# Layer-1 weight and image-context loads interleaved with the first batch's head loads on the sync queue, and a reordered tensor-engine step in layer 0

A Trainium2 kernel in raw Bass, reviewed for correctness before it was run.

## The reference

~~~python
import numpy as np
import jax
import jax.numpy as jnp
def _softmax(x, axis=-1):
    return jax.nn.softmax(x, axis=axis)
def _gelu(x):
    return jax.nn.gelu(x, approximate=True)
def _silu(x):
    return jax.nn.silu(x)
def _sigmoid(x):
    return jax.nn.sigmoid(x)
def _layernorm(x, axis=-1, eps=1e-05):
    m = jnp.mean(x, axis=axis, keepdims=True)
    v = jnp.var(x, axis=axis, keepdims=True)
    return (x - m) / jnp.sqrt(v + eps)
def _scatter_add(tgt, idx, src, axis=0):
    return tgt.at[idx].add(src)
def _segment_sum(src, seg, n):
    return jax.ops.segment_sum(src, seg, n)
kernel_name = 'mk_xattn_seq_d2_seqx_r4_e4fad8'
def setup_inputs(seed: int=0):
    np.random.seed(seed)
    _w = jnp.asarray
    def _rec_inputs():
        import jax
        import jax.numpy as jnp
        _rk = jax.random.key(seed)
        x = -0.0001108 + 0.9999 * jax.random.normal(jax.random.fold_in(_rk, 1), (4, 512, 320), jnp.float32)
        _lenS = 512 - jax.random.randint(jax.random.fold_in(_rk, 7), (4,), 0, max(1, 512 // 4) + 1, jnp.int32)
        _lenS2 = 512 - jax.random.randint(jax.random.fold_in(_rk, 8), (4,), 0, max(1, 512 // 4) + 1, jnp.int32)
        _ctx_2048P = jax.random.normal(jax.random.fold_in(_rk, 11), (4, 16, 512), jnp.float32)
        _ctx_2048c = jax.random.dirichlet(jax.random.fold_in(_rk, 511), 0.3 * jnp.ones((16,), jnp.float32), (4, 512))
        _ctx_2048t = jnp.einsum('bsk,bkd->bsd', _ctx_2048c, _ctx_2048P)
        _ctx_2048t = _ctx_2048t * jax.lax.rsqrt(jnp.mean(jnp.square(_ctx_2048t)) + 1e-12) * 0.953939
        ctx_2048 = -0.000395056 + 1.00006 * (_ctx_2048t + 0.3 * jax.random.normal(jax.random.fold_in(_rk, 611), (4, 512, 512), jnp.float32))
        fside_S_0 = jax.random.uniform(jax.random.fold_in(_rk, 12), (512,), jnp.float32, 0.0, 0.999706)
        return (x, ctx_2048, fside_S_0)
    x, ctx_2048, fside_S_0 = _rec_inputs()
    def _L0_xattn_setup():
        import jax, jax.numpy as jnp
        import numpy as np
        NUM_HEADS = 20
        TEXT_LEN = 77
        IP_SCALE = 1.0
        def _attend(q, k, v, sm_scale):
            scores = jnp.einsum('bhsd,bhld->bhsl', q, k) * sm_scale
            probs = jax.nn.softmax(scores, axis=-1)
            return jnp.einsum('bhsl,bhld->bhsd', probs, v)
        def _split_heads(x, h):
            b, s, c = x.shape
            return x.reshape(b, s, h, c // h).transpose(0, 2, 1, 3)
        def _merge_heads(x):
            b, h, s, d = x.shape
            return x.transpose(0, 2, 1, 3).reshape(b, s, h * d)
        key = jax.random.key(seed)
        ks = jax.random.split(key, 8)
        B, S, C, CC, L = (8, 1024, 320, 512, TEXT_LEN + 4)
        sd_q = 1.0 / np.sqrt(C)
        sd_kv = 1.0 / np.sqrt(CC)
        return {'hidden_states': jax.random.normal(ks[0], (B, S, C), jnp.float32), 'encoder_hidden_states': jax.random.normal(ks[1], (B, L, CC), jnp.float32), 'Wq': jax.random.normal(ks[2], (C, C), jnp.float32) * sd_q, 'Wk': jax.random.normal(ks[3], (C, CC), jnp.float32) * sd_kv, 'Wv': jax.random.normal(ks[4], (C, CC), jnp.float32) * sd_kv, 'Wk_ip': jax.random.normal(ks[5], (C, CC), jnp.float32) * sd_kv, 'Wv_ip': jax.random.normal(ks[6], (C, CC), jnp.float32) * sd_kv, 'Wo': jax.random.normal(ks[7], (C, C), jnp.float32) * sd_q, 'bo': jnp.zeros((C,), jnp.float32)}
    _L0_xattn_all = _L0_xattn_setup()
    _L0_xattn_in = {k: v for k, v in _L0_xattn_all.items() if k in ('Wq', 'Wk', 'Wv', 'Wk_ip', 'Wv_ip', 'Wo', 'bo')}
    del _L0_xattn_all
    def _L1_xattn_setup():
        import jax, jax.numpy as jnp
        import numpy as np
        HEADS = 20
        NUM_TOKENS = 4
        IP_SCALE = 1.0
        SEM_SCALE = 0.5
        RESCALE = 1.0
        EPS = 1e-12
        def _l2norm(x, axis=-1):
            n = jnp.sqrt(jnp.sum(x * x, axis=axis, keepdims=True))
            return x / jnp.maximum(n, EPS)
        key = jax.random.key(seed)
        ks = jax.random.split(key, 10)
        B, S, C = (2, 256, 320)
        T, E = (81, 512)
        inp = {'hidden_states': jax.random.normal(ks[0], (B, S, C), jnp.float32), 'encoder_hidden_states': jax.random.normal(ks[1], (B, T, E), jnp.float32), 'spatial_mask': jax.random.uniform(ks[2], (S,), jnp.float32), 'W_q': jax.random.normal(ks[3], (C, C), jnp.float32) * C ** (-0.5), 'W_k': jax.random.normal(ks[4], (E, C), jnp.float32) * E ** (-0.5), 'W_v': jax.random.normal(ks[5], (E, C), jnp.float32) * E ** (-0.5), 'W_k_ip': jax.random.normal(ks[6], (E, C), jnp.float32) * E ** (-0.5), 'W_v_ip': jax.random.normal(ks[7], (E, C), jnp.float32) * E ** (-0.5), 'W_out': jax.random.normal(ks[8], (C, C), jnp.float32) * C ** (-0.5), 'b_out': jnp.zeros((C,), jnp.float32)}
        return inp
    _L1_xattn_all = _L1_xattn_setup()
    _L1_xattn_in = {k: v for k, v in _L1_xattn_all.items() if k in ('W_q', 'W_k', 'W_v', 'W_k_ip', 'W_v_ip', 'W_out', 'b_out')}
    del _L1_xattn_all
    return {'x': x, 'ctx_2048': ctx_2048, 'fside_S_0': fside_S_0, 'L0_xattn_Wq': _L0_xattn_in['Wq'], 'L0_xattn_Wk': _L0_xattn_in['Wk'], 'L0_xattn_Wv': _L0_xattn_in['Wv'], 'L0_xattn_Wk_ip': _L0_xattn_in['Wk_ip'], 'L0_xattn_Wv_ip': _L0_xattn_in['Wv_ip'], 'L0_xattn_Wo': _L0_xattn_in['Wo'], 'L0_xattn_bo': _L0_xattn_in['bo'], 'L1_xattn_W_q': _L1_xattn_in['W_q'], 'L1_xattn_W_k': _L1_xattn_in['W_k'], 'L1_xattn_W_v': _L1_xattn_in['W_v'], 'L1_xattn_W_k_ip': _L1_xattn_in['W_k_ip'], 'L1_xattn_W_v_ip': _L1_xattn_in['W_v_ip'], 'L1_xattn_W_out': _L1_xattn_in['W_out'], 'L1_xattn_b_out': _L1_xattn_in['b_out']}
def reference(x, ctx_2048, fside_S_0, L0_xattn_Wq, L0_xattn_Wk, L0_xattn_Wv, L0_xattn_Wk_ip, L0_xattn_Wv_ip, L0_xattn_Wo, L0_xattn_bo, L1_xattn_W_q, L1_xattn_W_k, L1_xattn_W_v, L1_xattn_W_k_ip, L1_xattn_W_v_ip, L1_xattn_W_out, L1_xattn_b_out):
    import jax
    import jax.numpy as jnp
    def _L0_xattn_ref(hidden_states, encoder_hidden_states, Wq, Wk, Wv, Wk_ip, Wv_ip, Wo, bo):
        import jax, jax.numpy as jnp
        import numpy as np
        NUM_HEADS = 20
        TEXT_LEN = 77
        IP_SCALE = 1.0
        def _attend(q, k, v, sm_scale):
            scores = jnp.einsum('bhsd,bhld->bhsl', q, k) * sm_scale
            probs = jax.nn.softmax(scores, axis=-1)
            return jnp.einsum('bhsl,bhld->bhsd', probs, v)
        def _split_heads(x, h):
            b, s, c = x.shape
            return x.reshape(b, s, h, c // h).transpose(0, 2, 1, 3)
        def _merge_heads(x):
            b, h, s, d = x.shape
            return x.transpose(0, 2, 1, 3).reshape(b, s, h * d)
        residual = hidden_states
        B, S, C = hidden_states.shape
        H = NUM_HEADS
        D = C // H
        sm_scale = 1.0 / jnp.sqrt(jnp.asarray(D, hidden_states.dtype))
        text = encoder_hidden_states[:, :TEXT_LEN, :]
        ip = encoder_hidden_states[:, TEXT_LEN:, :]
        q = _split_heads(hidden_states @ Wq.T, H)
        k = _split_heads(text @ Wk.T, H)
        v = _split_heads(text @ Wv.T, H)
        out_text = _merge_heads(_attend(q, k, v, sm_scale))
        k_ip = _split_heads(ip @ Wk_ip.T, H)
        v_ip = _split_heads(ip @ Wv_ip.T, H)
        out_ip = _merge_heads(_attend(q, k_ip, v_ip, sm_scale))
        out = out_text + IP_SCALE * out_ip
        out = out @ Wo.T + bo
        return out + residual
    def _L1_xattn_ref(hidden_states, encoder_hidden_states, spatial_mask, W_q, W_k, W_v, W_k_ip, W_v_ip, W_out, b_out):
        import jax, jax.numpy as jnp
        import numpy as np
        HEADS = 20
        NUM_TOKENS = 4
        IP_SCALE = 1.0
        SEM_SCALE = 0.5
        RESCALE = 1.0
        EPS = 1e-12
        def _l2norm(x, axis=-1):
            n = jnp.sqrt(jnp.sum(x * x, axis=axis, keepdims=True))
            return x / jnp.maximum(n, EPS)
        B, S, C = hidden_states.shape
        H = HEADS
        Dh = C // H
        attn_scale = Dh ** (-0.5)
        residual = hidden_states
        text_ehs = encoder_hidden_states[:, :-NUM_TOKENS]
        ip_ehs = encoder_hidden_states[:, -NUM_TOKENS:]
        def heads(x):
            return x.reshape(B, -1, H, Dh).transpose(0, 2, 1, 3)
        q = heads(hidden_states @ W_q)
        k_t = heads(text_ehs @ W_k)
        v_t = heads(text_ehs @ W_v)
        scores_t = jnp.einsum('bhsd,bhtd->bhst', q, k_t) * attn_scale
        probs_t = jax.nn.softmax(scores_t, axis=-1)
        text_out = jnp.einsum('bhst,bhtd->bhsd', probs_t, v_t)
        text_out = text_out.transpose(0, 2, 1, 3).reshape(B, S, C)
        k_ip = heads(ip_ehs @ W_k_ip)
        v_ip = heads(ip_ehs @ W_v_ip)
        attn_scores = jnp.einsum('bhsd,bhnd->bhsn', q, k_ip) * attn_scale
        qsem = jnp.einsum('bhst,bte->bhse', probs_t, text_ehs)
        qsem = _l2norm(qsem)
        ip_n = _l2norm(ip_ehs)
        sem = jnp.einsum('bhse,bne->bhsn', qsem, ip_n)
        sem = jax.lax.stop_gradient(sem)
        fused = attn_scores + SEM_SCALE * sem
        probs_ip = jax.nn.softmax(fused, axis=-1)
        probs_ip = probs_ip * spatial_mask[None, None, :, None]
        ip_out = jnp.einsum('bhsn,bhnd->bhsd', probs_ip, v_ip)
        ip_out = ip_out.transpose(0, 2, 1, 3).reshape(B, S, C)
        out = text_out + IP_SCALE * ip_out
        out = out @ W_out + b_out
        out = out + residual
        return out / RESCALE
    x = _L0_xattn_ref(x, ctx_2048, L0_xattn_Wq, L0_xattn_Wk, L0_xattn_Wv, L0_xattn_Wk_ip, L0_xattn_Wv_ip, L0_xattn_Wo, L0_xattn_bo)
    x = _L1_xattn_ref(x, ctx_2048, fside_S_0, L1_xattn_W_q, L1_xattn_W_k, L1_xattn_W_v, L1_xattn_W_k_ip, L1_xattn_W_v_ip, L1_xattn_W_out, L1_xattn_b_out)
    return x
_drawn_inputs = setup_inputs
def setup_inputs(seed=0):
    import zlib
    import numpy as np
    out = dict(_drawn_inputs(seed))
    spreads = {'L0_xattn_bo': (0.0, 0.1), 'L1_xattn_b_out': (0.0, 0.1)}
    factors = {}
    for name, (base, spread) in spreads.items():
        noise = np.random.default_rng([zlib.crc32(name.encode()), seed]).standard_normal(out[name].shape)
        drawn = base * np.exp(spread * noise) if base else spread * noise
        out[name] = jnp.asarray(drawn.astype(out[name].dtype))
    for name, factor in factors.items():
        out[name] = (out[name] * factor).astype(out[name].dtype)
    return out
~~~

## The kernel before

This version passed the check below.

Parts that the change does not touch are left out, as marked.

~~~python
from contextlib import ExitStack
import concourse.bass as bass
from concourse import mybir
ACT = mybir.ActivationFunctionType
ALU = mybir.AluOpType
AX = mybir.AxisListType
F32 = mybir.dt.float32
F32R = mybir.dt.float32r
P = 128
BATCH, S, C, E, T = 4, 512, 320, 512, 512
HEADS, D = 20, 16
TEXT0 = 77
IPN = 4
IPS = BATCH * IPN
TEXT1 = T - IPN
SCALE = float(D) ** -0.5
SEM_SCALE = 0.5
EPS = 1e-12
SC = S // P
TB = T // P
EB = E // P
CB = [P, P, C - 2 * P]
CBN = len(CB)
C2 = 2 * P
KEYS1 = 2
BLOCKS = {"k0": CBN, "q0": CBN, "k1": KEYS1, "q1": CBN}
ROWS = {(name, m): P if (name, m) == ("k0", CBN - 1) else CB[m] for name in BLOCKS for m in range(BLOCKS[name])}
PART = D
SCORE_ROWS = 3 * PART
FULL_ROWS = 2 * SCORE_ROWS
SHIFT_ROW = FULL_ROWS
SHIFT_ROWS = 2
ALL_ROWS = SHIFT_ROW + SHIFT_ROWS
SLOTS = 4
TURNS = HEADS // SLOTS
SLOT_LOADS = 16
SHIFTS = (SHIFT_ROWS * 16, SHIFT_ROWS * SC * 16)
ROW_PARTS = {"q": (0, 0, 1), "k": (0, 1, 0)}
ROW_TARGETS = {"q": ((0, 1), (2,)), "k": ((0, 2), (1,))}
STORES = {"k0": (CBN + 1) * 2 * 16, "q0": CBN * 2 * 16, "k1": KEYS1 * 2 * 16, "q1": CBN * 2 * 16}
FIRST_LOADS = 2 * 3 * 16
HEAD_LOADS = (TURNS - 1) * SLOT_LOADS
V0W = 2 * (D + 1)
V0S = 2 * V0W
GA = T - P
GV = GA + D
GW = GV + D
GN = TEXT1 - P
OUT1 = 24
A1, V1, NA, NB = 0, IPN, IPN + D, IPN + D + 1
HO = IPN + 2 * D
SZW = IPN + 1
NEXT = (
# ... lines 54 to 57 left out
JOBS = (
# ... lines 59 to 68 left out
LATE = [("g", i) for i in range(TB)] + [("v1", t) for t in range(TB)]
BETWEEN = [("v0t", 0)] + [("v0i", t) for t in range(TB)] + [("tr1", m) for m in range(CBN)] + [("y", m) for m in range(CBN)]
JOB = {(name, m): k for k, (name, m, _) in enumerate(JOBS)}
FIRST_NEXT = JOB["k0", 0]
FREED_BY = [e for _, _, e in JOBS]
BEFORE = {e: [x for _, _, x in NEXT].count(e) for e in "AD"}
PER_B = {e: FREED_BY.count(e) for e in "AD"}
HIGHS1 = [(name, m) for name in ("k1", "q1") for m in range(BLOCKS[name])]
HIGHS = HIGHS1 + [(name, m) for m in range(CBN) for name in ("k0", "q0")]
FIRST = "first"
RING = 4
RING_NEXT = {("k0", 0): 2, ("q0", 0): 3, ("k0", 1): 0, ("q0", 1): 1, ("k0", 2): 2, ("q0", 2): 3}
RING_BEFORE = {("k0", 2): ("k0", 0), ("q0", 2): ("q0", 0)}
WEIGHTS = 16 * (4 + 6 + 2 * CBN + 1)
CREDIT = 8
CREDIT1 = 2 * CREDIT
def build(nc, xT, ctxT, ctx_ipT, mask, wkt, wq0, wk0, wv0, wki0, wvi0, wo0, bo0, wq1, wk1, wv1, wki1, wvi1, wo1, bo1, outT):
    with ExitStack() as ctx:
        def sb(name, shape, dt=F32):
            return ctx.enter_context(nc.sbuf_tensor(name, shape, dt))
        def sem(name):
            return ctx.enter_context(nc.semaphore(name))
        scratch_of = [nc.dram_tensor(f"parts{l}", [3, TURNS, D, SLOTS, 2, S], F32, kind="Internal").ap() for l in range(2)]
        scratch = {f"{n}{l}": scratch_of[l][:, :, :, :, i, :] for l in range(2) for i, n in enumerate("qk")}
        vip_dram = nc.dram_tensor("vip_rows", [IPS, C], F32, kind="Internal").ap()
        w_small = {n: sb(f"w_{n}", [P, CBN, C]) for n in ("q0", "o0", "q1", "o1")}
        width = {"k0": C2 + P, "ki0": C2 + P, "k1": C2, "ki1": C2}
        w_big = {n: sb(f"w_{n}", [P, EB, width.get(n, C)]) for n in ("k0", "v0", "ki0", "vi0", "k1", "v1", "ki1", "vi1")}
        w_kt = sb("w_kt", [P, EB, P])
        bias_o = [sb(f"bias_o{l}", [P, CBN]) for l in range(2)]
# ... lines 99 to 141 left out
        root = sb("root", [P, nd + IPN])
        ctx_ip = root[:, 0:EB * IPS].rearrange("p (e i) -> p e i", e=EB)
        ip_norm2 = sb("ip_norm2", [P, IPS])
        rip = sb("rip", [P, IPN])
# ... lines 146 to 150 left out
        parts = {n: halves[n[0]] for n in scratch}
        parts["q1"] = [x_sb[:, :, :].bitcast(F32R),
                       out_all[:, 0:CBN * S].rearrange("p (k s) -> p k s", k=CBN).bitcast(F32R)]
        ps_s = ctx.enter_context(nc.psum_tensor("ps_s", [P, 2, 512], F32))
        ps_t = ctx.enter_context(nc.psum_tensor("ps_t", [P, 2, 512], F32))
        ps_w = [ctx.enter_context(nc.psum_tensor(f"ps_w{i}", [P, 512], F32)) for i in range(2)]
        ps_b = ctx.enter_context(nc.psum_tensor("ps_b", [P, 512], F32))
        ps_m = ctx.enter_context(nc.psum_tensor("ps_m", [P, 512], F32))
# ... lines 159 to 162 left out
        weights0_in = {n: sem(f"weights0_in_{n}") for n in ("k", "rest", "q", "v")}
        weights_in = sem("weights_in")
        filled, built = sem("filled"), sem("built")
        ident_r_in = sem("ident_r_in")
# ... lines 167 to 171 left out
        high_in = sem("high_in")
        ctx_ip_in, ip_sq_in = sem("ctx_ip_in"), sem("ip_sq_in")
        ip_done, ip_in = sem("ip_done"), sem("ip_in")
        image_done, image_in = sem("image_done"), sem("image_in")
# ... lines 176 to 211 left out
        def jobs_done(b, k):
            if b is FIRST:
                return k - FIRST_NEXT
            return len(JOBS) * b + k + (0 if left_out(b, k) else len(NEXT))
        def freed_value(b, e, k):
            if b is FIRST:
                return CREDIT + FREED_BY[FIRST_NEXT:k].count(e)
            return PER_B[e] * b + CREDIT + FREED_BY[:k].count(e) + (0 if left_out(b, k) else BEFORE[e])
# ... lines 220 to 229 left out
        def run_batches(eng, batch):
            for b in range(BATCH):
                batch(b, b < BATCH - 1)
        def fill0(step, batch, b=FIRST):
            step(batch, -2, SLOTS - 2, -1, False, False, True, True, b)
            step(batch, -1, SLOTS - 1, -1, False, True, True, True, b)
        def rows_loaded(eng, b, l, k, turn):
            eng.wait_ge(rows_in[l][k % SLOTS], SHIFTS[l] * (TURNS * b + turn + k // SLOTS + 1))
        def run_heads0(step, eng, b):
            for turn in range(TURNS - 1):
                for k in range(SLOTS):
                    step(b, SLOTS * turn + k, k, turn, True, True, True, True)
            for k in range(SLOTS):
                step(b, HEADS - SLOTS + k, k, TURNS - 1, True, k < SLOTS - 1, k < SLOTS - 2, k < SLOTS - 3)
        def run_heads(step, eng, b, after_first=None):
            step(b, -2, SLOTS - 2, -1, False, False, True)
            step(b, -1, SLOTS - 1, -1, False, True, True)
            if after_first:
                after_first()
            for turn in range(TURNS - 1):
                for k in range(SLOTS):
                    step(b, SLOTS * turn + k, k, turn, True, True, True)
            for k in range(SLOTS):
                step(b, HEADS - SLOTS + k, k, TURNS - 1, True, k < SLOTS - 1, k < SLOTS - 2)
        def load_ctx(eng, batch):
            eng.dma_start(ctx_sb[:, :, :], ctxT[batch, :, :].rearrange("(k p) t -> p k t", p=P)).then_inc(ctx_in, 16)
        def load_x(eng, batch):
            eng.dma_start(x_sb[:, 0:2, :], xT[batch, 0:2 * P, :].rearrange("(k p) s -> p k s", p=P)).then_inc(x_in, 16)
            eng.dma_start(x_sb[0:CB[2], 2, :], xT[batch, 2 * P:C, :]).then_inc(x_in, 16)
        block = ctx.enter_context(nc.Block())
        @block.sync
        def _(sp):
            def load_big(n, src, there):
                sp.dma_start(w_big[n][:, :, :], src.rearrange("(k p) n -> p k n", p=P)).then_inc(there, 16)
            def load_small(n, src, there):
                sp.dma_start(w_small[n][:, 0:2, :], src[0:2 * P, :].rearrange("(k p) n -> p k n", p=P)).then_inc(there, 16)
                sp.dma_start(w_small[n][0:CB[2], 2, :], src[2 * P:C, :]).then_inc(there, 16)
            load_ctx(sp, 0)
            def load_keys(cols, there):
                for n, src in (("k0", wk0), ("ki0", wki0)):
                    sp.dma_start(w_big[n][:, :, cols], src[:, cols].rearrange("(k p) n -> p k n", p=P)).then_inc(there, 16)
            load_keys(slice(0, P), weights0_in["k"])
            load_x(sp, 0)
            load_small("q0", wq0, weights0_in["q"])
            load_keys(slice(P, C2 + P), weights0_in["rest"])
            sp.dma_start(w_kt[:, :, :], wkt.rearrange("(k p) n -> p k n", p=P)).then_inc(weights0_in["rest"], 16)
            load_big("v0", wv0, weights0_in["v"])
            load_big("vi0", wvi0, weights0_in["v"])
            sp.wait_ge(ip_shift_in, 1)
            sp.dma_start(k_slots[ALL_ROWS - 1:ALL_ROWS, :, :].bitcast(F32),
                         ip_shift[:, :].unsqueeze(1).to_broadcast([1, SLOTS, T])).then_inc(k_rows_in, 16)
            for n, src in (("k1", wk1), ("ki1", wki1)):
                load_big(n, src, weights_in)
            load_small("o0", wo0, weights_in)
            load_small("q1", wq1, weights_in)
            for n, src in (("v1", wv1), ("vi1", wvi1)):
                load_big(n, src, weights_in)
            sp.dma_start(ctx_ip[:, :, :], ctx_ipT.rearrange("(k p) t -> p k t", p=P)).then_inc(ctx_ip_in, 16)
            load_small("o1", wo1, weights_in)
            def load_biases():
                for l, src in ((0, bo0), (1, bo1)):
                    for m in range(CBN):
                        sp.dma_start(bias_o[l][0:CB[m], m:m + 1], src[m * P:m * P + CB[m], :]).then_inc(weights_in, 16)
                sp.dma_start(mask_sb[:, :], mask).then_inc(weights_in, 16)
            def store(name, m, to=None, first=0):
                to = to or name
                rows = scratch[to].rearrange("i g d k s -> (g d k) i s")[P * m:P * m + CB[m], :, :]
                for part, at in enumerate(ROW_TARGETS[name[0]]):
                    src = parts[name][part].bitcast(F32)[first:first + CB[m], m, :]
                    dst = rows[:, at[0]:at[-1] + 1:max(at[-1] - at[0], 1), :]
                    sp.dma_start(dst, src.unsqueeze(1).to_broadcast([CB[m], len(at), S])).then_inc(stored[name], 16)
            def first_heads(l, name):
                of_all = q_slots if name[0] == "q" else k_slots
                for i, part in enumerate(ROW_PARTS[name[0]]):
                    sp.dma_start(of_all[i:SCORE_ROWS:3, :, :].bitcast(F32),
                                 parts[name][part].bitcast(F32)[0:D * SLOTS, 0, :]).then_inc(first_in[l], 16)
            def load_slots(b, l, turn, k):
                used = HEADS * b + SLOTS * (turn - 1) + k + 1
                sp.wait_ge(pt_block[l], TB * used + CREDIT1)
                sp.dma_start(slots[0:SCORE_ROWS, k, :, :].bitcast(F32),
                             scratch_of[l][:, turn, :, k, :, :].rearrange("p d i s -> d p i s")).then_inc(slots_in[l][k], 16)
            def split_and_loaded(b, batch, l, names):
                for name, m in [job for job in HIGHS if job[0] in names]:
                    wait_freed(sp, b, name, m)
                    sp.sem_inc(passed, 1)
                    if m == 0:
                        first_heads(l, name)
                    store(name, m)
                    if ROWS[name, m] > CB[m]:
                        store(name, m, "k1", CB[m])
                shift(batch, l, 0, 0)
                shift(batch, l, 1, 1)
                for name in names:
                    sp.wait_ge(stored[name], STORES[name] * (batch + 1))
                sp.sem_inc(passed, 1)
                for turn in range(TURNS - 1):
                    for k in range(SLOTS):
                        load_slots(batch, l, turn + 1, k)
                        shift(batch, l, SLOTS * turn + k + 2, (k + 2) % SLOTS)
                for k in range(2, SLOTS):
                    shift(batch, l, HEADS - SLOTS + k, k)
                if l == 0 and b is not FIRST:
                    store_outputs(b)
            def shift(b, l, n, k):
                if l == 0:
                    sp.wait_ge(max_half, 2 * (HEADS * b + n + 1) + CREDIT)
                    for r in range(SHIFT_ROWS):
                        sp.dma_start(q_slots[SHIFT_ROW + r:SHIFT_ROW + r + 1, k, :].bitcast(F32),
                                     row_max[0][k % 2][:, r, :].bitcast(F32)).then_inc(rows_in[0][k], 16)
                else:
                    for c in range(SC):
                        sp.wait_ge(max_chunk, SC * (HEADS * b + n) + c + 1 + CREDIT)
                        for r in range(SHIFT_ROWS):
                            sp.dma_start(q_slots[SHIFT_ROW + r:SHIFT_ROW + r + 1, k, P * c:P * c + P].bitcast(F32),
                                         row_max[1][k % 2][:, c, :].bitcast(F32)).then_inc(rows_in[1][k], 16)
            def store_outputs(b):
                for m in range(CBN):
                    wait_freed(sp, b, "y", m)
                    sp.sem_inc(passed, 1)
                    sp.dma_start(outT[b, m * P:m * P + CB[m], :], x1_sb[0:CB[m], m, :]).then_inc(y_out, 16)
            def store_ip_values():
                sp.wait_ge(ip_in, 1)
                sp.sem_inc(passed, 1)
                sp.dma_start(vip_dram, vip[:, :]).then_inc(vip_stored, 16)
            def repeat_ip_values(batch):
                sp.wait_ge(vip_stored, 16)
                for i in range(IPN):
                    row = IPN * batch + i
                    sp.dma_start(vip_rep[:, i, :], vip_dram[row:row + 1, :].to_broadcast([P, C])).then_inc(vip_rep_in, 16)
            def spread_ip_values(batch):
                sp.wait_ge(diag_zero, 1)
                sp.sem_inc(passed, 1)
                for h in range(HEADS):
                    sp.dma_start(vip_diag[IPN * h:IPN * h + IPN, D * h:D * h + D],
                                 vip_dram[IPN * batch:IPN * batch + IPN, D * h:D * h + D]).then_inc(diag_in, 16)
            split_and_loaded(FIRST, 0, 0, ("k0", "q0"))
            load_biases()
            for b in range(BATCH):
                split_and_loaded(b, b, 1, ("k1", "q1"))
                if b == 0:
                    store_ip_values()
                if b < BATCH - 1:
                    repeat_ip_values(b)
                else:
                    spread_ip_values(b)
# ... lines 375 to 379 left out
        def _(pool):
# ... lines 381 to 387 left out
            nc.gpsimd.affine_select(out=ident[:, :], in_=ident[:, :], compare_op=ALU.not_equal, fill=1.0, base=0,
                                    pattern=[[-1, P]], channel_multiplier=1).then_inc(built, 1)
            def step0(b, n, k, turn, use, transposed, scores, scores_next, last=FIRST):
                par = k % 2
                if transposed:
# ... lines 393 to 410 left out
            def values_of(b, head, par):
# ... lines 412 to 415 left out
                nc.gpsimd.tensor_tensor(gram[par][:, :, GV:GW], src, gram[par][:, :, GA:GV].bitcast(F32), ALU.subtract)\
                    .then_inc(v_in, 1)
            def step1(b, n, k, turn, use, transposed, scores):
                par = k % 2
                g = HEADS * b + n
# ... lines 421 to 437 left out
                if scores:
                    pool.wait_ge(p_chunk, SC * (g + 3) + CREDIT)
                    pool.sem_inc(passed, 1)
                    nc.gpsimd.tensor_copy(sz_all[:, n + 2, :, 0:IPN + 1], sz[par][:, :, 0:IPN + 1]).then_inc(sz_moved, 1)
            wait_freed(pool, FIRST, "v0i", TB - 1)
            pool.sem_inc(passed, 1)
            fill0(step0, 0)
            def batch(b, ahead):
                run_heads0(step0, pool, b)
                def gram_ready():
                    pool.wait_ge(stored["q1"], STORES["q1"] * (b + 1))
                    wait_freed(pool, b, "v1", TB - 1)
                    pool.sem_inc(passed, 1)
                    values_of(b, 0, 0)
# ... lines 452 to 468 left out
        def _(act):
# ... lines 470 to 474 left out
            def high(b, name, m):
                wait_job(act, b, name, m)
                rows = ROWS[name, m]
                nc.scalar.activation(parts[name][0][0:rows, m, :], bank(name, m)[0:rows, :], ACT.Copy,
                                     scale=-SCALE if name == "q1" else 1.0).then_inc(high_in, 1)
            def expT(b, l, n, par, t):
                g = HEADS * b + n
# ... lines 482 to 490 left out
                nc.scalar.activation(probsT[:, t, :], ps_t[:, t % 2, :], ACT.Exp, scale=scale).then_inc(pt_block[l], 1)
            def step0(b, n, k, turn, use, transposed, scores, scores_next, last=FIRST):
                par = k % 2
                if transposed and not use:
# ... lines 495 to 503 left out
                if transposed:
                    expT(b, 0, n, par, 3)
            def step1(b, n, k, turn, use, transposed, scores):
                par = k % 2
                g = HEADS * b + n
# ... lines 509 to 521 left out
                if second:
                    gram_rows(b, 2)
                    act.wait_ge(stored["k1"], STORES["k1"] * (b + 1))
                for c in range(SC):
                    if scores and c == 0:
# ... lines 527 to 565 left out
            def v1_rows(b, t):
                wait_job(act, b, "v1", t)
                nc.scalar.activation(v1_sb[:, t, :], bank("v1", t)[:, 0:C], ACT.Copy).then_inc(freed["A"], 1)
            def move_transposed(b, name):
                for m in range(CBN):
# ... lines 571 to 581 left out
            def batch(b, ahead):
# ... lines 583 to 588 left out
                def context_done():
                    if ahead:
                        act.wait_ge(stored["q1"], STORES["q1"] * (b + 1))
                        load_ctx(act, b + 1)
                        load_x(act, b + 1)
# ... lines 594 to 623 left out
        def _(dve):
# ... lines 625 to 650 left out
            CHAIN_B = 26
# ... lines 652 to 655 left out
            def low(b, name, m):
                wait_job(dve, b, name, m)
                k = HIGHS.index((name, m))
                dve.wait_ge(high_in, k - len(HIGHS1) + 1 if b is FIRST else len(HIGHS) * b + 2 * CBN + k + 1)
                rows = ROWS[name, m]
                high = parts[name][0][0:rows, m, :].bitcast(F32)
# ... lines 662 to 676 left out
            def maxima0(b, head, half, par=0):
# ... lines 678 to 680 left out
                nc.vector.tensor_reduce(out=row_max[0][par][:, 1, cs], in_=ps_s[:, :, TEXT0:T],
                                        axis=AX.X, op=ALU.max).then_inc(max_half, 1)
            def step0(b, n, k, turn, use, transposed, scores, scores_next, last=FIRST):
                par = k % 2
                outputs = transposed and not use and last is not FIRST
# ... lines 686 to 711 left out
                if transposed:
                    lowT(b, 0, n, par, 2)
            def step1(b, n, k, turn, use, transposed, scores):
                par = k % 2
                g = HEADS * b + n
# ... lines 717 to 788 left out
            def batch(b, ahead):
                links[0] = 0
                if b == 0:
                    dve.wait_ge(ctx_ip_in, 16)
                    nc.vector.tensor_tensor(ip_sq[:, :, :], ctx_ip[:, :, :], ctx_ip[:, :, :], ALU.mult).then_inc(ip_sq_in, 1)
                run_heads0(step0, dve, b)
                dve.wait_ge(o_moved, HEADS * (b + 1) + CREDIT)
                o0 = out_all[:, :].rearrange("p (n w) -> p n w", w=V0W)
                zr = stat[:, :, 0:2]
                link(b, nc.vector.reciprocal(zr, o0.rearrange("p n (a w) -> p n a w", a=2)[:, :, :, D]))
                nc.vector.tensor_tensor(wide[0], o0[:, :, 0:D], stat[:, :, 0:1].to_broadcast([P, nd, D]), ALU.mult)
                link(b, nc.vector.tensor_tensor(wide[1], o0[:, :, D + 1:2 * D + 1], stat[:, :, 1:2].to_broadcast([P, nd, D]), ALU.mult))
                by_head = heads_out[:, :, :].rearrange("p c (h d) -> p h c d", d=D)
                w4 = [w.rearrange("p (h c) d -> p h c d", c=SC) for w in wide]
                nc.vector.tensor_tensor(by_head, w4[0], w4[1], ALU.add).then_inc(heads_ready, 1)
                lows(b, "k1")
                dve.wait_ge(y_out, 16 * CBN * b + 16)
                for m in range(CBN):
                    wait_job(dve, b, "x1", m)
                    nc.vector.scalar_tensor_tensor(out=x1_sb[0:CB[m], m, :], in0=bank("x1", m)[0:CB[m], :],
                                                   scalar=bias_o[0][0:CB[m], m:m + 1], in1=x_sb[0:CB[m], m, :],
                                                   op0=ALU.add, op1=ALU.add).then_inc(freed["D"], 1)
                lows(b, "q1")
                run_heads(step1, dve, b)
                dve.wait_ge(out_moved, HEADS * (b + 1) + CREDIT)
                dve.wait_ge(sz_moved, HEADS * (b + 1))
                o1 = out_all[:, 0:nd * OUT1].rearrange("p (n w) -> p n w", w=OUT1)
                szf = sz_all[:, :, :, :].rearrange("p h c w -> p (h c) w")
                rz, n2, rn = stat[:, :, 2:3], stat[:, :, 3:4], stat[:, :, 4:5]
                top, tot = stat[:, :, 5:6], stat[:, :, 6:7]
                link(b, nc.vector.reciprocal(rz, szf[:, :, IPN:IPN + 1]))
                link(b, nc.vector.tensor_tensor(n2, o1[:, :, NA:NA + 1], o1[:, :, NB:NB + 1], ALU.add))
                link(b, nc.vector.tensor_tensor(n2, n2, rz, ALU.mult))
                link(b, nc.vector.tensor_tensor(n2, n2, rz, ALU.mult))
# ... lines 823 to 831 left out
                dve.wait_ge(vip_stored, 16)
                link(b, nc.vector.tensor_tensor(fused[:, :, :], o1[:, :, A1:A1 + IPN], rn.to_broadcast([P, nd, IPN]), ALU.mult))
                for i in range(IPN):
                    last = nc.vector.tensor_scalar(fused[:, :, i], fused[:, :, i], rip[:, i:i + 1], SEM_SCALE / 2, ALU.mult, ALU.mult)
# ... lines 836 to 843 left out
                if ahead:
                    nc.vector.tensor_tensor(wide[0], o1[:, :, V1:V1 + D], rz.to_broadcast([P, nd, D]), ALU.mult)
                    low(b, "k0", 1)
                else:
                    o4 = o1.rearrange("p (h c) w -> p h c w", c=SC)
                    rz4 = stat[:, :, 2].rearrange("p (h c) -> p h c", c=SC)
                    for c in range(SC):
# ... lines 851 to 894 left out
            for name, m in HIGHS[len(HIGHS1):]:
                low(FIRST, name, m)
            fill0(step0, 0)
            run_batches(dve, batch)
        @block.tensor
        def _(pe):
# ... lines 901 to 932 left out
            def scoresT_of(l, g, k, t):
                pe.wait_ge(pt_block[l], TB * (g + 1) + t - 1 + CREDIT1)
                scoresT_block((k + 1) % SLOTS, t, ps_t[:, t % 2, :]).then_inc(st_block[l], 1)
            def wait_slot(b, l, k, turn, ahead):
                pe.wait_ge(slots_in[l][(k + ahead) % SLOTS], HEAD_LOADS * b + SLOT_LOADS * (turn + (k + ahead) // SLOTS) + CREDIT)
            def step0(b, n, k, turn, use, transposed, scores, scores_next, last=FIRST):
                par = k % 2
                g = HEADS * b + n
                def scores_half(ahead, half):
                    if half == 0 and ahead == 3:
                        wait_slot(b, 0, k, turn, 3)
                    pe.wait_ge(max_half, 2 * (g + ahead) + half + CREDIT)
                    for i in range(2):
                        last = scores_chunk(0, (k + ahead) % SLOTS, 2 * half + i, ps_s[:, i, :])
                    last.then_inc(s_half, 1)
                def values_high(t):
                    pe.wait_ge(pt_block[0], TB * g + t + 1 + CREDIT1)
                    mm(ps_w[par][0:V0S, :], v0_slot[par][:, t, :], probsT_high[par][:, t, :], t == 0, False)
                def values_low(t):
                    if t != 1:
                        pe.wait_ge(low_block[0], (TB - 1) * g + max(t, 1) + CREDIT)
                    else:
                        pe.wait_ge(low_second, g + 1 + CREDIT)
                    return mm(ps_w[par][0:V0S, :], v0_slot[par][:, t, :], probsT_low[par][:, t, :], False, t == TB - 1)
                first, second = not use and not transposed, not use and transposed
                output = second and last is not FIRST
                if first:
                    pe.wait_ge(first_in[0], FIRST_LOADS * (b + 1))
                    wait_freed(pe, last, "q0", 1)
                if second:
                    wait_freed(pe, last, "q0", 2)
                if first:
                    scores_half(2, 0)
                    values0(last)
                if scores:
                    scores_half(2, 1)
                if output:
                    wait_freed(pe, last, "tr1", CBN - 1)
                    by_channels(last, "y", "o1", heads_outT, (0,))
                if use:
                    pe.wait_ge(oT_moved, g - 1 + CREDIT)
                    pe.wait_ge(v0_in, g + 1)
                    values_high(0)
                    values_high(1)
                    values_high(2)
                if transposed:
                    rows_loaded(pe, b, 0, k + 1, turn)
                    scoresT_of(0, g, k, 0)
                if use:
                    values_high(3)
                if transposed:
                    scoresT_of(0, g, k, 1)
                if output:
                    by_channels(last, "y", "o1", heads_outT, (1,))
                if use:
                    values_low(0)
                    values_low(1)
                    values_low(2)
                if scores_next and not first:
                    scores_half(3, 0)
                if use:
                    values_low(3).then_inc(oT_done, 1)
                if transposed:
                    scoresT_of(0, g, k, 2)
                    scoresT_of(0, g, k, 3)
                if output:
                    by_channels(last, "y", "o1", heads_outT, (2,))
                if first and last is not FIRST:
                    transposed_heads(last, "tr1", 1)
                if first:
                    scores_half(3, 0)
                if use:
                    pe.wait_ge(oT_moved, g + 1 + CREDIT)
                    pe.wait_ge(o_moved, g + CREDIT)
                    pe.sem_inc(passed, 1)
                    for c in range(SC):
                        last_one = nc.tensor.transpose(ps_b[:, V0S * c:V0S * c + V0S], outT0[par][:, P * c:P * c + P],
                                                       ident[0:V0S, 0:V0S])
                    last_one.then_inc(o_done, 1)
            def step1(b, n, k, turn, use, transposed, scores):
                par = k % 2
                g = HEADS * b + n
                key_rows = [P] * (TB - 1) + [P - IPN]
                def gram_product(c):
                    pe.wait_ge(z_done, SC * g + c - 1 + CREDIT)
                    out, cols = ps_w[c % 2], slice(P * c, P * c + P)
                    for t in range(TB):
                        rows, lo = key_rows[t], P * max(t, 1) - P
                        high = probsT_high[par][0:rows, t, cols]
                        mm(out[:, lo:GW], high, gram[par][0:rows, t, lo:GW], t == 0, False)
                        mm(out[:, lo:GA], high, gram_low[0:rows, t, lo:GA], False, False)
                    for t in range(TB):
                        rows, lo = key_rows[t], P * max(t, 1) - P
                        if c == 0:
                            pe.wait_ge(low_block[1], TB * g + t + 1 + CREDIT)
                        last = mm(out[:, lo:GV], probsT_low[par][0:rows, t, cols], gram[par][0:rows, t, lo:GV], False, t == TB - 1)
                    last.then_inc(w_done, 1)
                def scores_of(c):
                    if c == 0:
                        wait_slot(b, 1, k, turn, 2)
                    pe.wait_ge(p_chunk, SC * (g + 2) + c - 1 + CREDIT)
                    scores_chunk(1, (k + 2) % SLOTS, c, ps_s[:, c % 2, :]).then_inc(s_chunk, 1)
                first, second = not use and not transposed, not use and transposed
                if first:
                    pe.wait_ge(first_in[1], FIRST_LOADS * (b + 1))
                def first_block(pair):
                    pe.wait_ge(zb_done, 2 * g + pair + CREDIT)
# ... lines 1040 to 1055 left out
                if second:
                    gram_of_context(b, 3)
                    by_keys(b, "v1", "v1", 0)
                if use:
                    gram_product(1)
                if transposed:
                    rows_loaded(pe, b, 1, k + 1, turn)
                    scoresT_of(1, g, k, 0)
                if scores:
# ... lines 1065 to 1069 left out
                if second:
                    by_keys(b, "v1", "v1", 1)
                if use:
                    first_block(1)
# ... lines 1074 to 1078 left out
                if second:
                    by_keys(b, "v1", "v1", 2)
                if scores:
                    scores_of(3)
# ... lines 1083 to 1086 left out
                if second:
                    by_keys(b, "v1", "v1", 3)
                if use:
                    gram_product(3)
            def image_tokens():
                pe.wait_ge(ctx_ip_in, 16)
                pe.wait_ge(ip_sq_in, 1)
                for m in range(KEYS1):
                    over_e(ps_m[0:CB[m], IPS * m:IPS * m + IPS], lambda e: w_big["ki1"][:, e, m * P:m * P + CB[m]],
                           lambda e: ctx_ip[:, e, :])
                over_e(ps_m[:, IPS * CBN:IPS * CBN + IPS], lambda e: ones[:, :].to_broadcast([P, P]), lambda e: ip_sq[:, e, :])
                over_e(ps_m[0:IPS, P:P + C], lambda e: ctx_ip[:, e, :], lambda e: w_big["vi1"][:, e, :]).then_inc(ip_done, 1)
            def image_keys(b, m):
                pe.wait_ge(ip_in, 1)
                return mm(bank("k1", m)[0:CB[m], TEXT1:T], ident[0:CB[m], 0:CB[m]], k_ip[0:CB[m], m, IPN * b:IPN * b + IPN], True, True)
            def keys(b, name, split, text, ms):
                for m in ms:
                    out, cols = free_bank(b, name, m), slice(m * P, m * P + P)
                    over_e(out[:, 0:text], lambda e: w_big[name][:, e, cols], lambda e: ctx_sb[:, e, 0:text])
                    last = image_keys(b, m) if name == "k1" else \
                        over_e(out[:, text:T], lambda e: w_big[split][:, e, cols], lambda e: ctx_sb[:, e, text:T])
                    last.then_inc(job_done, 1)
# ... lines 1109 to 1122 left out
            def queries_keys0(b, batch):
                pe.wait_ge(ctx_in, 16 * batch + 16)
                if b is FIRST:
                    pe.wait_ge(weights0_in["k"], 32)
                for m in range(CBN):
                    if m == 1 and b is FIRST:
                        pe.wait_ge(weights0_in["rest"], 48)
                    if m < CBN - 1:
# ... lines 1131 to 1133 left out
                    if m == 0:
                        pe.wait_ge(x_in, 32 * batch + 32)
                        if b is FIRST:
                            pe.wait_ge(weights0_in["q"], 32)
                    by_channels(b, "q0", "q0", x_sb, (m,))
            def values0(b):
                if b is FIRST:
                    pe.wait_ge(weights0_in["v"], 32)
                over_e(free_bank(b, "v0t", 0)[0:TEXT0, 0:C], lambda e: ctx_sb[:, e, 0:TEXT0],
# ... lines 1143 to 1167 left out
            def batch(b, ahead):
                run_heads0(step0, pe, b)
                pe.wait_ge(weights_in, WEIGHTS)
                if b == 0:
                    image_tokens()
                keys(b, "k1", "ki1", TEXT1, range(KEYS1))
                transposed_heads(b, "tr0", 0)
                wait_freed(pe, b, "tr0", CBN - 1)
                by_channels(b, "x1", "o0", heads_outT)
                wait_freed(pe, b, "x1", CBN - 1)
                by_channels(b, "q1", "q1", x1_sb)
                def before_use():
                    wait_freed(pe, b, "g", TB - 1)
                    wait_freed(pe, b, "v1", TB - 1)
                    pe.sem_inc(passed, 1)
                run_heads(step1, pe, b, before_use)
# ... lines 1184 to 1190 left out
                else:
                    heads_with_image(b)
                    by_channels(b, "y", "o1", heads_outT)
            queries_keys0(FIRST, 0)
            pe.wait_ge(built, 1)
# ... lines 1196 to 1200 left out
def kernel(x, ctx_2048, fside_S_0, L0_xattn_Wq, L0_xattn_Wk, L0_xattn_Wv, L0_xattn_Wk_ip, L0_xattn_Wv_ip, L0_xattn_Wo,
# ... lines 1202 to 1238 left out
    for name, a in given.items():
        a = np.ascontiguousarray(a)
        arrays[f"in_{name}"] = a
        args.append(nc.dram_tensor(f"in_{name}", a.shape, mybir.dt.from_np(a.dtype), kind="ExternalInput").ap())
    out = nc.dram_tensor("outT", [BATCH, C, S], F32, kind="ExternalOutput").ap()
# ... lines 1244 to 1247 left out
~~~

## The change

The layer-1 weights are not needed until layer 0 of the first batch is over, yet they and the image context sat in front of that batch's score-row traffic on the sync queue. The change spreads them over the first six slots of the first `split_and_loaded` through `load_layer1(k)`, so the first heads start sooner and the large loads run beneath layer 0. In the tensor engine's `step0`, the first half of the next head's scores now comes ahead of `values_low(2)`, so that VectorE receives its next maxima earlier.

~~~diff
--- before.py
+++ after.py
@@ -277,16 +277,23 @@
             load_big("vi0", wvi0, weights0_in["v"])
             sp.wait_ge(ip_shift_in, 1)
             sp.dma_start(k_slots[ALL_ROWS - 1:ALL_ROWS, :, :].bitcast(F32),
                          ip_shift[:, :].unsqueeze(1).to_broadcast([1, SLOTS, T])).then_inc(k_rows_in, 16)
-            for n, src in (("k1", wk1), ("ki1", wki1)):
-                load_big(n, src, weights_in)
-            load_small("o0", wo0, weights_in)
-            load_small("q1", wq1, weights_in)
-            for n, src in (("v1", wv1), ("vi1", wvi1)):
-                load_big(n, src, weights_in)
-            sp.dma_start(ctx_ip[:, :, :], ctx_ipT.rearrange("(k p) t -> p k t", p=P)).then_inc(ctx_ip_in, 16)
-            load_small("o1", wo1, weights_in)
+            def load_layer1(k):
+                if k == 0:
+                    load_big("vi1", wvi1, weights_in)
+                if k == 1:
+                    sp.dma_start(ctx_ip[:, :, :], ctx_ipT.rearrange("(k p) t -> p k t", p=P)).then_inc(ctx_ip_in, 16)
+                    load_big("ki1", wki1, weights_in)
+                if k == 2:
+                    load_big("k1", wk1, weights_in)
+                if k == 3:
+                    load_small("o0", wo0, weights_in)
+                    load_small("q1", wq1, weights_in)
+                if k == 4:
+                    load_big("v1", wv1, weights_in)
+                if k == 5:
+                    load_small("o1", wo1, weights_in)
             def load_biases():
                 for l, src in ((0, bo0), (1, bo1)):
                     for m in range(CBN):
                         sp.dma_start(bias_o[l][0:CB[m], m:m + 1], src[m * P:m * P + CB[m], :]).then_inc(weights_in, 16)
@@ -325,8 +332,10 @@
                 for turn in range(TURNS - 1):
                     for k in range(SLOTS):
                         load_slots(batch, l, turn + 1, k)
                         shift(batch, l, SLOTS * turn + k + 2, (k + 2) % SLOTS)
+                        if b is FIRST:
+                            load_layer1(SLOTS * turn + k)
                 for k in range(2, SLOTS):
                     shift(batch, l, HEADS - SLOTS + k, k)
                 if l == 0 and b is not FIRST:
                     store_outputs(b)
@@ -986,12 +995,12 @@
                     by_channels(last, "y", "o1", heads_outT, (1,))
                 if use:
                     values_low(0)
                     values_low(1)
-                    values_low(2)
                 if scores_next and not first:
                     scores_half(3, 0)
                 if use:
+                    values_low(2)
                     values_low(3).then_inc(oT_done, 1)
                 if transposed:
                     scoresT_of(0, g, k, 2)
                     scoresT_of(0, g, k, 3)
~~~

## The check

The check is the build for the chip, then a run in the instruction-level simulator with its race detector on. The run must end, and the outputs must be finite and agree with the reference within bounds. The ways it can end:

A. it passes
B. a data race: two accesses to the same memory (SBUF, PSUM or DRAM) that nothing orders, a PSUM bank conflict among them
C. a semaphore race: a wait that different increments can meet, or an increment or clear that is not ordered with a wait and can change what the wait sees
D. deadlock or hang: instructions wait on each other for ever, whether the build finds the cycle, the simulator stops, or the run times out
E. NaN or inf turns up in an output or on the way
F. wrong values: finite, but they differ from the reference by more than the check allows
G. a read of memory that was never written or still holds another tile's data, or an access out of bounds
H. the build refuses the kernel: no space, an operand or instruction that the hardware rules do not allow, or a check of the builder such as low-precision accumulation
I. the chip stops the program with an error

## The review, before the run

**Load counts.** `load_layer1` is called with 0..15 and acts on 0..5. It issues four big loads (`vi1`, `ki1`, `k1`, `v1`) and three small pairs (`o0`, `q1`, `o1`) on `weights_in`. With six biases and the mask that is 4 + 6 + 6 + 1 transfers, which equals `WEIGHTS`. `b is FIRST` holds for one call only, so nothing is loaded twice. Safe.

**Late weights.** PE reads them after `pe.wait_ge(weights_in, WEIGHTS)`, a full total placed after `run_heads0`. Sharing the semaphore is safe because only the total is awaited.

**PE reorder.** `scores_half(3, 0)` writes `ps_s`, while the open accumulation is in `ps_w[par]`, a different tensor and bank. The group still starts at `values_high(0)` and stops at `values_low(3)`. `values_low` keeps its own waits on `low_block` and `low_second`. `scores_half(3, 0)` waits for the maximum of head n+2's second half, whose scores PE issued earlier in the same step. The hidden VectorE order could cost time here, but no cycle is visible.

**`ctx_ip`.** This load is the place that deserves the least trust, because its consumer is earlier than those of the weights. VectorE's `batch` begins, for b == 0, with `dve.wait_ge(ctx_ip_in, 16)` and only then calls `run_heads0(step0, dve, b)`. VectorE therefore executes no step n >= 0 until the image context has landed. Before the change the load was issued ahead of `split_and_loaded(FIRST, ...)`, so the wait was always met. Now its only issue point is `load_layer1(1)`.

What the sync engine must pass to get there, with batch 0 and l = 0:
- turn 0, k = 0: `load_slots` wants `pt_block[0]` >= 4 + 16, which is head 0's exponentials from the fill. That is reachable.
- turn 0, k = 0: `shift(0, 0, 2, 2)` wants `max_half` >= 2·(0 + 2 + 1) + 8 = 14, which is six maxima beyond the credit.
- turn 0, k = 1: `load_slots` wants `pt_block[0]` >= 8 + 16, and `shift(0, 0, 3, 3)` wants `max_half` >= 16. Only after these is `ctx_ip` issued.

How many maxima VectorE can make before its wait follows from `fill0`, which is only steps -2 and -1:
- Step -2 covers head 0 half 0, head 0 half 1 and head 1 half 0.
- Step -1 covers head 1 half 1 and head 2 half 0.

That is five, so `max_half` stands at 13. PE's own waits `2 * (g + ahead) + half + CREDIT` confirm both the numbering and the starting credit of 8. The sixth maximum, head 2 half 1, belongs to step 0. PE issues those scores in step 0, and VectorE reduces them in its own step 0, behind `ctx_ip_in`.

The cycle is closed. The sync engine waits at `shift(0, 0, 2, 2)` for 14 with 13 present. VectorE waits for `ctx_ip_in`. The load that would raise it comes later in the sync engine's own program. The Trainium skill's page "DMA: Bandwidth & Descriptors" states that a DMA's semaphore waits happen on the issuing sequencer before dispatch, so a later transfer cannot overtake a blocked wait. PE also stops, at `scores_half(3, 0)` in step 0, which wants 14 too.

Hidden `step0` lines on VectorE cannot rescue this. Even one extra maximum in the fill would leave `shift(0, 0, 3, 3)`, which needs all of head 3. No other engine loads `ctx_ip`, since the diff moved its only load.

Values, shapes and dtypes of the moved transfers are unchanged. No early read of an unloaded buffer is visible, because the consumers still wait. The failure is a stall in the first batch, before any output.

Chances: A 2%, B 1%, C 1%, D 94%, E 0%, F 1%, G 1%, H 0%, I 0%.

Forecast: D

## The result

The version deadlocked.

~~~text
DeadlockException: Deadlock detected!
simulate(): machine quiescent with 34 timeline(s) still parked — deadlock:
  core 0 I-110: parked on SemWait { wait: SyncWait { sync_type: semaphore, id: 153, ant_name: Some("max_half"), wait_mode: sem_ge_imm, wait_value: Some(14), wait_reg: None }, receive_overhead_ns: 0 }
  core 0 I-13402: parked on DeviceAcquire { device: Engine { engine: PE, component: WAIT_STAGE }, role: OTHER, parts: DeviceParts { mask: 65535, mode: 0 } }
  core 0 I-13402: parked on SemWait { wait: SyncWait { sync_type: semaphore, id: 153, ant_name: Some("max_half"), wait_mode: sem_ge_imm, wait_value: Some(14), wait_reg: None }, receive_overhead_ns: 29 }
  core 0 I-13403: parked on DeviceAcquire { device: Engine { engine: PE, component: WAIT_STAGE }, role: OTHER, parts: DeviceParts { mask: 65535, mode: 0 } }
  core 0 I-13405: parked on DeviceAcquire { device: Engine { engine: PE, component: WAIT_STAGE }, role: OTHER, parts: DeviceParts { mask: 65535, mode: 0 } }
  core 0 I-13407: parked on DeviceAcquire { device: Engine { engine: PE, component: WAIT_STAGE }, role: OTHER, parts: DeviceParts { mask: 65535, mode: 0 } }
  core 0 I-13409: parked on DeviceAcquire { device: Engine { engine: PE, component: WAIT_STAGE }, role: OTHER, parts: DeviceParts { mask: 65535, mode: 0 } }
  core 0 I-13411: parked on DeviceAcquire { device: Engine { engine: PE, component: WAIT_STAGE }, role: OTHER, parts: DeviceParts { mask: 65535, mode: 0 } }
  core 0 I-13414: parked on DeviceAcquire { device: Engine { engine: PE, component: WAIT_STAGE }, role: OTHER, parts: DeviceParts { mask: 65535, mode: 0 } }
  core 0 I-1911: parked on SemWait { wait: SyncWait { sync_type: semaphore, id: 179, ant_name: Some("oT_moved"), wait_mode: sem_ge_imm, wait_value: Some(9), wait_reg: None }, receive_overhead_ns: 8 }
  core 0 I-3987: parked on SemWait { wait: SyncWait { sync_type: semaphore, id: 178, ant_name: Some("oT_done"), wait_mode: sem_ge_imm, wait_value: Some(1), wait_reg: None }, receive_overhead_ns: 8 }
  core 0 I-3989: parked on DeviceAcquire { device: Engine { engine: Activation, component: WAIT_STAGE }, role: OTHER, parts: DeviceParts { mask: 65535, mode: 0 } }
  core 0 I-3991: parked on DeviceAcquire { device: Engine { engine: Activation, component: WAIT_STAGE }, role: OTHER, parts: DeviceParts { mask: 65535, mode: 0 } }
  core 0 I-3993: parked on DeviceAcquire { device: Engine { engine: Activation, component: WAIT_STAGE }, role: OTHER, parts: DeviceParts { mask: 65535, mode: 0 } }
[cut]
~~~

## The repair

A later version passed the same check. Against the failing version:

~~~diff
--- before.py
+++ after.py
@@ -272,23 +272,23 @@
             load_x(sp, 0)
             load_small("q0", wq0, weights0_in["q"])
             load_keys(slice(P, C2 + P), weights0_in["rest"])
             sp.dma_start(w_kt[:, :, :], wkt.rearrange("(k p) n -> p k n", p=P)).then_inc(weights0_in["rest"], 16)
             load_big("v0", wv0, weights0_in["v"])
             load_big("vi0", wvi0, weights0_in["v"])
             sp.wait_ge(ip_shift_in, 1)
             sp.dma_start(k_slots[ALL_ROWS - 1:ALL_ROWS, :, :].bitcast(F32),
                          ip_shift[:, :].unsqueeze(1).to_broadcast([1, SLOTS, T])).then_inc(k_rows_in, 16)
+            sp.dma_start(ctx_ip[:, :, :], ctx_ipT.rearrange("(k p) t -> p k t", p=P)).then_inc(ctx_ip_in, 16)
             def load_layer1(k):
                 if k == 0:
                     load_big("vi1", wvi1, weights_in)
                 if k == 1:
-                    sp.dma_start(ctx_ip[:, :, :], ctx_ipT.rearrange("(k p) t -> p k t", p=P)).then_inc(ctx_ip_in, 16)
                     load_big("ki1", wki1, weights_in)
                 if k == 2:
                     load_big("k1", wk1, weights_in)
                 if k == 3:
                     load_small("o0", wo0, weights_in)
                     load_small("q1", wq1, weights_in)
                 if k == 4:
                     load_big("v1", wv1, weights_in)
                 if k == 5:
~~~

## Which parts matter

Each of these was run through the same check:

- only the part of the repair at lines 281 to 281 (from `def load_layer1(k):`) of the failing version: passed the check
- only the part of the repair at lines 285 to 285 (from `sp.dma_start(ctx_ip[:, :, :], ctx_ipT.rearrange("(k p) t -> p k t", p=`) of the failing version: deadlocked, as before

## Why

The fault is where the image-context load now sits in the sync engine's program. The change moved `sp.dma_start(ctx_ip[:, :, :], ...).then_inc(ctx_ip_in, 16)` from before `split_and_loaded(FIRST, 0, 0, ("k0", "q0"))` into `if k == 1:` of `load_layer1`.

**Code order on the sync engine.** In `split_and_loaded(FIRST, ...)` the loop body runs `load_slots`, then `shift`, then `load_layer1(SLOTS * turn + k)`. At turn 0, k = 0 the shift is `shift(0, 0, 2, 2)`. Its wait is `2 * (HEADS * b + n + 1) + CREDIT` = 2·3 + 8 = 14. The `ctx_ip` load comes one trip later, after `shift(0, 0, 3, 3)` as well.

**Code order on VectorE.** `fill0` runs before `batch`. Then `batch` for b == 0 executes `dve.wait_ge(ctx_ip_in, 16)`, and only then `run_heads0(step0, dve, b)`.

**The count.** By PE's waits `2 * (g + ahead) + half + CREDIT`, the fill issues five halves:
- step -2: head 0 half 0, head 0 half 1 and head 1 half 0, after waits for 8, 9 and 10;
- step -1: head 1 half 1 and head 2 half 0, after waits for 11 and 12.

VectorE's maxima for these bring `max_half` to 13. In step 0 PE passes the wait for 13 and issues head 2 half 1. VectorE would reduce it in its own step 0, which lies behind the `ctx_ip_in` wait.

So the sync engine waits for 14 from VectorE, and VectorE waits for a load that the sync engine has not issued. PE joins them at `scores_half(3, 0)` in step 0, which also needs 14.

**The message.** I-110 and I-13402 are both parked on `max_half` with `wait_value: Some(14)`. Entries I-13402 to I-13414 also sit in PE's wait stage. The park on `oT_done` for 1 follows, because `values_low(3).then_inc(oT_done, 1)` comes after the blocked `scores_half(3, 0)`. The park on `oT_moved` for 9 is consistent with head 0's output never being finished.

**The repair.** The inserted line issues the `ctx_ip` load right after the `k_rows_in` load, before `split_and_loaded` and hence before any `max_half` wait. The runs of parts decide. The insertion alone passed, although `load_layer1(1)` then loads the same data a second time. Deleting the line under `k == 1` alone deadlocked as before, since `ctx_ip` is then never loaded. The insertion is a cure, because VectorE's wait no longer depends on work behind itself. The deletion only removes the duplicate load.

The other loads in `load_layer1` and the PE reorder around `values_low(2)` stay in the passing version, so neither causes the deadlock. The weights tolerate the move because PE's printed wait for `WEIGHTS` comes after `run_heads0`.

**Not settled.** The tool list is cut, and no printed line shows VectorE parked on `ctx_ip_in`. The value 13 and the engine of I-110 are likewise not printed; they are read from the code. VectorE's `step0` body is mostly left out. Issuing the load under `k == 0` should not help, because `shift(0, 0, 2, 2)` still precedes it; not run.

## On a chip

A chip should hang as well: the cycle is in the programs of the sync engine and VectorE, and does not depend on timing. This rests on the code and on the Trainium skill's page "Debugging Trainium Hangs", which lists unsatisfiable semaphore waits as a cause of kernel hangs; no chip run is shown.

## The review in hindsight

The review was right in both letter and cause. The deciding step was to find the earliest consumer of each moved load. It set `dve.wait_ge(ctx_ip_in, 16)`, which precedes `run_heads0(step0, dve, b)`, apart from PE's late wait for `WEIGHTS`. It then counted what the sync engine must pass first: 14 wanted at `shift(0, 0, 2, 2)`, five maxima from `fill0`, 13 present.

Both parks on `max_half` at 14, the sync engine's shift and PE's `scores_half(3, 0)` in step 0, were predicted before the run. The two results for the parts of the repair agree with its account.

It also cleared the PE reorder and the `weights_in` count, and both remain in the passing version. The number of maxima on VectorE rested on PE's waits, since most of VectorE's `step0` is left out. The review narrowed that gap by arguing that one extra maximum in the fill would still leave `shift(0, 0, 3, 3)` unmet. No real flaw shows.

## What to carry to other kernels

When a load moves later in an engine's program, find the earliest wait on its semaphore in every engine, not only the obvious consumer. Then list each wait that the issuing engine must now pass before the load, and ask whether any of them needs work that lies behind the consumer's wait. Loads moved as a group need this check one by one: here the weights could move behind the `shift` waits and the small `ctx_ip` load could not.
